# A change to a kernel

A Trainium2 kernel in raw Bass. Each change is traced through the code before it is run; then its result is given, and at the end why.

## The inputs

The reference program's inputs, by name, type and shape:

~~~text
L0_attn_x: float32 [1, 2048, 128]
L0_attn_Wk: float32 [128, 128]
L0_attn_bk: float32 [128]
L0_attn_Wv: float32 [128, 128]
L0_attn_bv: float32 [128]
L0_attn_ln_g: float32 [128]
L0_attn_ln_b: float32 [128]
L0_attn_Wo: float32 [128, 128]
L0_attn_bo: float32 [128]
L0_ffn_Wqkv: float32 [6, 128, 3072]
L0_ffn_q_scale: float32 [6, 64]
L0_ffn_k_scale: float32 [6, 64]
L0_ffn_Wo: float32 [6, 1024, 128]
L0_ffn_ln_g: float32 [6, 128]
L0_ffn_ln_b: float32 [6, 128]
L0_ffn_W1: float32 [6, 128, 682]
L0_ffn_b1: float32 [6, 682]
L0_ffn_W2: float32 [6, 341, 128]
L0_ffn_b2: float32 [6, 128]
L0_c: float32 [1, 128]
L0_wmod: float32 [128, 768]
~~~

## The kernel

This version passes the check below. Parts that the changes do not touch are left out, as marked.

~~~python
import numpy as np
import concourse.bass as bass
from concourse import mybir
from contextlib import ExitStack
F32 = mybir.dt.float32
BF16 = mybir.dt.bfloat16
I32 = mybir.dt.int32
ALU = mybir.AluOpType
ACT = mybir.ActivationFunctionType
AX = mybir.AxisListType.X
N, D = 2048, 128
P = 128
NT = N // P
LAYERS, H, DH, W = 6, 16, 64, 32
HP = H // 2
NW = P // W
INNER = H * DH
DI = 341
# ... lines 19 to 24 stand in the diff
MASKED = -1e30
RSQRT_MAGIC = 0x5F3759DF
C_ID, C_TRI, C_ONE, C_AVG, C_CEN, C_MASK, C_MASK0 = 0, 128, 256, 384, 512, 640, 704
# ... lines 28 to 34 stand in the diff
A_MOD, A_T1, A_KV, A_CUM, A_T2, A_WO, A_T3, C_T = range(1, 9)
FREE = 1
NEWTON = 3
NORM_LINKS = 1 + 2 + 3 * NEWTON
PERM = [[0, 1, 2, 3], [1, 0, 3, 2], [2, 3, 0, 1], [3, 2, 1, 0]]
SIGN = [[1, 1, 1, 1], [-1, 1, -1, 1], [-1, 1, 1, -1], [-1, -1, 1, 1]]
def program(nc, x_d, cst_d, row_d, c_d, wmod_d, wkv_d, woa_d, tab_d, scl_d, wqkv_d, wo_d, w1_d, w2_d, prm_d,
            out_d):
    ctx = ExitStack()
    with ctx:
        def sb(name, shape, dt=F32):
            return ctx.enter_context(nc.sbuf_tensor(name, shape, dt))
        def sem(name):
            return ctx.enter_context(nc.semaphore(name))
        cst = sb("cst", [P, C_END])
# ... lines 50 to 54 left out
        xT = sb("xT", [P, 1 + N])
        wbuf = sb("wbuf", [P, 3 * INNER])
        wo = sb("wo", [P, HP, D])
        w1 = sb("w1", [P, 2 * DI])
        w2 = sb("w2", [P, 3, D])
        prm = sb("prm", [P, LAYERS, L_END])
        pl = sb("pl", [P, L_END])
# ... lines 62 to 64 left out
        xs = sb("xs", [P, P])
        sq = sb("sq", [P, 2 * INNER])
        tr = sb("tr", [P, 4, 2, 512])
        t1, t2 = (tr[:, 2 * j:2 * j + 2, :, :].rearrange("p a b n -> p (a b n)") for j in range(2))
        u = sb("u", [P, 2 * INNER])
        ss = sb("ss", [P, 2 * H])
        rn = sb("rn", [P, 2 * H])
        ra = sb("ra", [P, 2 * H])
        vs = sb("vs", [P, 2, HP * DH])
        vf = sb("vf", [P, 2, NW, HP * DH])
        qT = sb("qT", [P, HP, P])
        kT = sb("kT", [P, 2, HP, W + P])
        pr = sb("pr", [P, H, 2 * W])
        mx = sb("mx", [P, H])
        rs = sb("rs", [P, H])
        ri = sb("ri", [P, H])
        pT = sb("pT", [P, HP, P])
# ... lines 82 to 90 stand in the diff
        ps = ctx.enter_context(nc.psum_tensor("ps", [P, 8, 512], F32))
        v_scr = nc.dram_tensor("v_scratch", [W + N, 2 * HP * DH], F32, kind="Internal").ap()
        in_x, in_cst, in_vec, in_wa = sem("in_x"), sem("in_cst"), sem("in_vec"), sem("in_wa")
        in_tab, in_prm, zero_row = sem("in_tab"), sem("in_prm"), sem("zero_row")
        in_wqkv, in_wo, in_w12 = sem("in_wqkv"), sem("in_wo"), sem("in_w12")
        cleared, tabs_ready, masks_ready = sem("cleared"), sem("tabs_ready"), sem("masks_ready")
        a_dve, a_act, a_pe = sem("a_dve"), sem("a_act"), sem("a_pe")
        xs_ready, proj_done, v_evac = sem("xs_ready"), sem("proj_done"), sem("v_evac")
        v_stored, v_frames = sem("v_stored"), sem("v_frames")
        squared, rotated, added, sq_summed, link = sem("squared"), sem("rotated"), sem("added"), sem("sq_summed"), sem("link")
        q_normed, k_normed, q_trans, k_trans = sem("q_normed"), sem("k_normed"), sem("q_trans"), sem("k_trans")
        q_evac, k_evac, k_carried = sem("q_evac"), sem("k_evac"), sem("k_carried")
        scored, max_ready, shifted, exp_done = sem("scored"), sem("max_ready"), sem("shifted"), sem("exp_done")
        sum_ready, rsum_ready = sem("sum_ready"), sem("rsum_ready")
# ... lines 105 to 120 stand in the diff
            for s in (v_evac, k_normed, v_frames, av_done, y_done, proj_done, k_trans, scored, rotated, v_stored, sq_summed,
                      f_ag, f_y, shifted, x_added, o_normed, added, p_trans, o_trans, f_x):
                sp.sem_inc(s, FREE)
            sp.dma_start(x1[:, :, :], x_d.rearrange("(t p) d -> p t d", p=P)).then_inc(in_x, 16)
            sp.dma_start(cst[:, :], cst_d).then_inc(in_cst, 16)
            sp.dma_start(st[:, 0:1], c_d).then_inc(in_vec, 16)
            sp.dma_start(wo[:, 0:6, :], wmod_d.rearrange("p (a d) -> p a d", d=D)).then_inc(in_vec, 16)
            sp.dma_start(row[:, :], row_d.partition_broadcast(P)).then_inc(in_vec, 16)
            sp.dma_start(w1[:, 0:256], wkv_d).then_inc(in_wa, 16)
            sp.dma_start(w1[:, 256:384], woa_d).then_inc(in_wa, 16)
            sp.dma_start(scl[:, :, :], scl_d.partition_broadcast(P)).then_inc(in_tab, 16)
            sp.dma_start(tab[:, :, :], tab_d.rearrange("(t p) c -> p t c", p=P)).then_inc(in_tab, 16)
            sp.dma_start(prm[:, :, :], prm_d).then_inc(in_prm, 16)
            sp.wait_ge(cleared, 1)
# ... lines 135 to 162 stand in the diff
            sp.wait_ge(v_stored, LAYERS * NT * 16 + FREE)
            sp.wait_ge(v_frames, LAYERS * NT * 64 + FREE)
        @block.gpsimd
        def _(pool):
            pool.memset(vf[:, :, :, :], 0.0).then_inc(cleared, 1)
            pool.memset(kT[:, :, :, :], 0.0).then_inc(cleared, 1)
            pool.memset(xT[:, 0:1], 0.0).then_inc(cleared, 1)
            pool.wait_ge(in_cst, 16)
            pool.tensor_copy(identb[:, :], ident).then_inc(masks_ready, 1)
            for m, c in enumerate((C_MASK, C_MASK0)):
                pool.tensor_copy(maskb[:, m, :, :], cst[:, c:c + 2 * W].unsqueeze(1).broadcast_to([P, 8, 2 * W])).then_inc(masks_ready, 1)
            def finish_qk(g):
                pool.wait_ge(k_trans, g * 2 + FREE)
                uh = u[:, :].rearrange("p (j c h d) -> p j c h d", j=2, c=2, d=DH)
                th = tr[:, :, :, :].rearrange("p (j c) s (h d) -> p j c s h d", j=2, d=DH)
                for j in range(2):
                    pool.wait_ge(rotated, g * 4 + 2 * j + 2 + FREE)
                    for x in range(2):
                        lo, hi = slice(32 * x, 32 * x + 32), slice(32 - 32 * x, 64 - 32 * x)
                        pool.tensor_tensor(uh[:, j, :, :, lo], th[:, j, :, 0, :, lo], th[:, j, :, 1, :, hi], ALU.add).then_inc(added, 1)
                pool.wait_ge(link, g * NORM_LINKS + NORM_LINKS)
                for j, done in enumerate((q_normed, k_normed)):
                    pool.wait_ge(added, g * 4 + 2 * j + 2 + FREE)
# ... lines 186 to 199 stand in the diff
            def did(ins, sem_=a_act):
                step[0] += 1
                ins.then_inc(sem_, 1)
                return step[0]
            act.wait_ge(in_vec, 48)
            assert did(act.activation(st[:, 1:2], st[:, 0:1], ACT.Exp, scale=-1.0)) == AA_EXPC
            act.wait_ge(a_dve, AD_XC1)
            assert did(act.activation(tok(t2), tok(t1), ACT.Square)) == AA_SQ1
            act.wait_ge(a_pe, A_T1)
            assert did(act.activation(u[:, 0:N], ps[:, 0:4, :].rearrange("p b n -> p (b n)"), ACT.Copy)) == AA_HT
            act.wait_ge(a_dve, AD_KV)
            assert did(act.activation(sq[:, 0:N], t1[:, 0:N], ACT.Square)) == AA_KSQ
            act.wait_ge(a_pe, A_CUM)
# ... lines 213 to 222 left out
            def evac_v(g):
                act.wait_ge(v_stored, g * 16 + FREE)
                for a in range(2):
                    act.wait_ge(proj_done, g * 6 + a + 5 + FREE)
                    act.activation(vs[:, a, :], ps[:, V_BANK[a], :], ACT.Copy).then_inc(v_evac, 1)
            def squares(g, chunks):
                act.wait_ge(sq_summed, g + FREE)
                for c in chunks:
                    act.wait_ge(proj_done, g * 6 + c + 1 + FREE)
                    act.activation(sq[:, c * 512:c * 512 + 512], ps[:, QK_BANK[c], :], ACT.Square).then_inc(squared, 1)
            def probabilities(g):
                act.wait_ge(shifted, g + 1 + FREE)
                act.activation(pr[:, :, :], pr[:, :, :], ACT.Exp, scale=8.0).then_inc(exp_done, 1)
            def evac_p(g):
                act.wait_ge(av_done, g + FREE)
                for b in range(2):
                    act.wait_ge(p_trans, g * 2 + b + 1 + FREE)
                    act.activation(pT[:, 4 * b:4 * b + 4, :], bank(2 + b), ACT.Copy).then_inc(p_evac, 1)
            def evac_q(g):
                act.wait_ge(scored, g + FREE)
                act.activation(kT[:, :, :, 0:W], kT[:, :, :, P:P + W], ACT.Copy, scale=cst[:, C_KS:C_KS + 1]).then_inc(k_carried, 1)
                for b in range(2):
                    act.wait_ge(q_trans, g * 2 + b + 1)
                    act.activation(qT[:, 4 * b:4 * b + 4, :], bank(2 + b), ACT.Copy).then_inc(q_evac, 1)
            def evac_k(g, b):
                act.wait_ge(k_carried, g + 1)
                act.wait_ge(k_trans, g * 2 + b + 1 + FREE)
                for a in range(2):
                    r = slice(DH * a, DH * a + DH)
                    act.activation(kT[r, a, 4 * b:4 * b + 4, W:W + P], bank(b)[r], ACT.Copy).then_inc(k_evac, 1)
            def evac_o(g):
                act.wait_ge(y_done, g + FREE)
                for b in range(2):
                    act.wait_ge(o_trans, g * 2 + b + 1 + FREE)
# ... lines 257 to 269 stand in the diff
                    probabilities(g)
                    squares(g + 2, (2, 3))
                    evac_v(g + 2)
                    evac_p(g)
                    evac_q(g + 1)
# ... lines 275 to 308 stand in the diff
            def did(ins):
                step[0] += 1
                ins.then_inc(a_pe, 1)
                return step[0]
            def tile(b, t):
                return ps[:, b + t // 4, (t % 4) * P:(t % 4) * P + P]
            pe.wait_ge(a_dve, AD_SILU)
            for j in range(2):
                mm = pe.matmul(ps[:, 6 + j, 0:384], st2[:, 0:P], wo[:, 3 * j:3 * j + 3, :], start=True, stop=True)
            assert did(mm) == A_MOD
            pe.wait_ge(a_dve, AD_H)
            for t in range(NT):
                mm = pe.transpose(tile(0, t), tok(sq)[:, t, :], ident)
# ... lines 322 to 325 left out
            for t in range(NT):
                mm = pe.matmul(ps[:, t // 2, (t % 2) * 256:(t % 2) * 256 + 256], u[:, t * P:t * P + P], w1[:, 0:256], start=True, stop=True)
            assert did(mm) == A_KV
            pe.wait_ge(a_dve, AD_PRE)
            for t in range(NT):
                mm = pe.matmul(tile(0, t), cst[:, C_TRI:C_TRI + P], tok(u)[:, t, :], start=True, stop=(t == 0))
                if t:
                    mm = pe.matmul(tile(0, t), cst[:, C_ONE:C_ONE + P], pre[:, t, :], start=False, stop=True)
            assert did(mm) == A_CUM
            pe.wait_ge(a_dve, AD_N)
            for t in range(NT):
                mm = pe.transpose(tile(4, t), tok(u)[:, t, :], ident)
            assert did(mm) == A_T2
            pe.wait_ge(a_act, AA_NT)
            for t in range(NT):
                mm = pe.matmul(tile(0, t), t1[:, t * P:t * P + P], w1[:, 256:384], start=True, stop=True)
            assert did(mm) == A_WO
            pe.wait_ge(a_dve, AD_H2)
# ... lines 344 to 359 stand in the diff
                    mm = pe.transpose(ps[:, bk, j * P:j * P + P], src[:, (4 * b + j) * P:(4 * b + j + 1) * P], ident)
                mm.then_inc(done, 1)
            def transpose_qk(g, projected):
                pe.wait_ge(q_normed, g + 1)
                pe.wait_ge(v_evac, projected * 2 + FREE)
                for b in range(2):
                    transpose4(2 + b, u[:, 0:INNER], b, q_trans)
                pe.wait_ge(k_normed, g + 1 + FREE)
                pe.wait_ge(rotated, projected * 4 - 2 + FREE)
                for b in range(2):
                    transpose4(b, u[:, INNER:2 * INNER], b, k_trans)
            def scores(g, m):
                pe.wait_ge(k_evac, g * 4 + 4)
                pe.wait_ge(q_evac, g * 2 + 2)
                pe.wait_ge(shifted, g + FREE)
                for b in range(2):
                    bk = ps[:, 4 + b, :]
# ... lines 377 to 384 left out
            def transpose_p(g, projected):
                pe.wait_ge(exp_done, g + 1)
                pf = pr[:, :, :].rearrange("p h n -> p (h n)")
                for b in range(2):
                    pe.wait_ge(v_evac, projected * 2 - 1 + b + FREE)
                    transpose4(2 + b, pf, b, p_trans)
            def values(g, projected):
                pe.wait_ge(v_frames, g * 64 + 64 + FREE)
                pe.wait_ge(o_normed, g + FREE)
                for b in range(2):
                    pe.wait_ge(rotated, projected * 4 - 1 + b + FREE)
                    pe.wait_ge(p_evac, g * 2 + 1 + b)
                    for j in range(4):
                        hp = 4 * b + j
                        for w in range(NW):
                            last = pe.matmul(ps[W * w:W * w + W, 6 + b, j * P:j * P + P],
                                             pT[:, hp, W * w:W * w + W], vf[:, :, w, hp * DH:hp * DH + DH],
                                             start=True, stop=True)
                last.then_inc(av_done, 1)
            def transpose_o(g, transposed):
                pe.wait_ge(o_normed, g + 1 + FREE)
                for b in range(2):
                    pe.wait_ge(q_evac, transposed * 2 - 1 + b)
                    transpose4(2 + b, o, b, o_trans)
            def project_o(g, transposed):
                pe.wait_ge(k_evac, transposed * 4 - 2)
                pe.wait_ge(x_added, g + FREE)
                for k in range(HP):
# ... lines 413 to 483 stand in the diff
            assert did(mm) == C_T
        @block.vector
        def _(v):
            step = [0]
            def did(ins):
                step[0] += 1
                ins.then_inc(a_dve, 1)
                v.wait_ge(a_dve, step[0])
                return step[0]
            def rsqrt(y, s, a):
                yield lambda: v.tensor_scalar(a.bitcast(I32), s.bitcast(I32), 1, None, ALU.arith_shift_right)
                yield lambda: v.tensor_scalar(y.bitcast(I32), a.bitcast(I32), -1.0, float(RSQRT_MAGIC), ALU.mult, ALU.add)
                for _ in range(NEWTON):
                    yield lambda: v.scalar_tensor_tensor(a, y, -0.5, y, ALU.mult, ALU.mult)
                    yield lambda: v.tensor_tensor(a, a, s, ALU.mult)
                    yield lambda: v.scalar_tensor_tensor(y, a, 1.5, y, ALU.add, ALU.mult)
            def centre(dst, src):
                do = did
                do(v.tensor_reduce(st[:, 0:NT], src, AX, ALU.add))
                do(v.tensor_scalar(st[:, 0:NT], st[:, 0:NT], -1.0 / D, None, ALU.mult))
                return do(v.tensor_tensor(dst, src, st[:, 0:NT].unsqueeze(2).broadcast_to([P, NT, D]), ALU.add))
# ... lines 505 to 587 left out
            def stage(t, g):
                v.wait_ge(proj_done, g * 6 + FREE)
                v.tensor_scalar(xs[0:64, :], xT[0:64, bass.ds(t * P + 1, P)], 1.0, None, ALU.mult).then_inc(xs_ready, 1)
                v.tensor_scalar(xs[64:P, :], xT[64:P, bass.ds(t * P, P)], 1.0, None, ALU.mult).then_inc(xs_ready, 1)
# ... lines 592 to 599 left out
            def sum_squares(g):
                v.wait_ge(squared, g * 4 + 4)
                v.tensor_reduce(ss[:, :], sq[:, :].rearrange("p (h d) -> p h d", d=DH), AX, ALU.add).then_inc(sq_summed, 1)
            def inv_norms(g):
                v.wait_ge(sq_summed, g + 1 + FREE)
                v.wait_ge(k_normed, g + FREE)
                v.tensor_scalar(ss[:, :], ss[:, :], NORM_GUARD, None, ALU.max).then_inc(link, 1)
                for n, newton in enumerate(rsqrt(rn[:, :], ss[:, :], ra[:, :])):
                    v.wait_ge(link, g * NORM_LINKS + n + 1)
                    newton().then_inc(link, 1)
            def shift_by_max(g):
                v.wait_ge(scored, g + 1 + FREE)
                v.wait_ge(p_trans, g * 2 + FREE)
                s = ps[:, 4:6, :].rearrange("p b (h n) -> p (b h) n", n=2 * W)
                v.tensor_reduce(mx[:, :], s, AX, ALU.max).then_inc(max_ready, 1)
                v.wait_ge(max_ready, g + 1)
                v.tensor_tensor(pr[:, :, :], s, mx[:, :].unsqueeze(2).broadcast_to([P, H, 2 * W]), ALU.subtract).then_inc(shifted, 1)
            def inv_sums(g):
                v.wait_ge(exp_done, g + 1)
                v.tensor_reduce(rs[:, :], pr[:, :, :], AX, ALU.add).then_inc(sum_ready, 1)
                v.wait_ge(sum_ready, g + 1)
                v.reciprocal(ri[:, :], rs[:, :]).then_inc(rsum_ready, 1)
            def output(g):
                v.wait_ge(rsum_ready, g + 1)
                v.wait_ge(av_done, g + 1 + FREE)
                v.wait_ge(o_trans, g * 2 + FREE)
                a = ps[:, 6:8, :].rearrange("p b (h n) -> p (b h) n", n=DH)
                v.tensor_tensor(o.rearrange("p (h n) -> p h n", n=DH), a,
                                ri[:, :].unsqueeze(2).broadcast_to([P, H, DH]), ALU.mult).then_inc(o_normed, 1)
            def add_x(t, g):
                v.wait_ge(y_done, g + 1 + FREE)
                xt = xT[:, bass.ds(t * P + 1, P)]
# ... lines 632 to 648 stand in the diff
                    shift_by_max(g)
                    rotate(t + 2, g + 2)
                    inv_sums(g)
                    output(g)
# ... lines 653 to 696 stand in the diff
            n = did(v.tensor_tensor(x1[:, :, :], x1[:, :, :], tok(t1), ALU.add))
            assert n == C_OUT, n
def rotary_tables():
    f = np.float32
    half = np.arange(0, DH, 2, dtype=f)
    inv_freq = (f(1) / np.power(f(10000), half / f(DH))).astype(f)
    pos = np.arange(N, dtype=f)
    freqs = (pos[:, None] * inv_freq[None, :]).astype(f).astype(np.float64)
    base = ((half + f(0.4 * DH)) / f(1.4 * DH)).astype(np.float64)
    scale = base[None, :] ** ((np.arange(N) % P - P // 2) / (W // 2))[:, None]
# ... lines 707 to 736 left out
    qs, ks = a["L0_ffn_q_scale"], a["L0_ffn_k_scale"]
    w2 = np.zeros((LAYERS, 3 * P, D), f)
# ... lines 739 to 767 left out
~~~

## The check

Each version is built for the chip and then run in the instruction-level simulator with its race detector on. The run must end, and the outputs must be finite and agree with the reference within bounds. A version can fail by a data race, a semaphore race, a deadlock, NaN or inf, wrong values, a read of memory that it has not written, or a refusal by the build. The simulator fills memory that was never written with NaN and refuses most reads of bytes that still belong to an earlier tile. The race detector takes semaphore waits and drains, with what follows from them, as order. Queue order serves between TensorE's matmuls and transposes, except in the row-tile case below; on another engine it does not order a compute instruction's write after an earlier compute instruction's read, whatever the distance. It also counts as data races, when nothing orders them, two engines on one PSUM bank and 32-partition quadrant, reads included; two matmuls from different row tiles of one tiling mode into one bank and quadrant; and two Pool instructions in which different Q7 cores both read or both write the same 16 partitions, the cores being counted from each operand's start partition. A wait on an engine's compute instruction covers its earlier compute instructions. Most reads of SBUF or PSUM bytes last written under another tensor's name are refused, padding included.

## Change 1, to the kernel above

~~~diff
--- before.py
+++ after.py
@@ -19,6 +19,7 @@
 CH = 512
 NC_ = N // CH
 NQ = N * D // (P * 4)
+PARTS = [(0, NT - CH // P), (NT - CH // P, NT)]
 KT = [128, 128, DI - 256]
 LN_EPS = 1e-5
 NORM_GUARD = 1e-24
@@ -28,7 +29,9 @@
 C_KS, C_RSQ, C_EPS, C_END = 768, 769, 785, 786
 R_BKV, R_G, R_B, R_BO, R_END = 0, 256, 384, 512, 640
 L_G, L_B, L_B2, L_BA, L_BG, L_END = 0, 1, 2, 3, 6, 9
-GATE_BANK, A_BANK = [0, 1, 2], [3, 4, 5]
+GATE_BANK, A_BANK, Y_BANK = 4, 5, 3
+CENTRE_BANK, STD_BANK, STAT_BANK = [1, 4, 5, 1], [4, 6, 7, 2], 1
+STAT_ROW, STAT_BIAS = 128, 16
 QK_BANK, V_BANK = [0, 1, 6, 7], [2, 3]
 AD_SILU, AD_MOD, AD_XC1, AD_H, AD_KV, AD_PRE, AD_XC2, AD_N, AD_XC3, AD_H2, C_OUT = 4, 18, 21, 37, 40, 97, 129, 145, 152, 168, 170
 AA_EXPC, AA_SQ1, AA_HT, AA_KSQ, AA_MEM, AA_SQ2, AA_NT, AA_SQ3, A_XT = range(1, 10)
@@ -82,9 +85,12 @@
         od = sb("od", [P, 2 * INNER])
         o = od[:, 0:INNER]
         oT = od[:, INNER:2 * INNER].rearrange("p (k n) -> p k n", n=P)
-        st = sb("st", [P, 512])
-        st2 = sb("st2", [P, 512])
-        st3 = sb("st3", [P, 512])
+        fg = sb("fg", [P, 3, CH])
+        st, st2, st3 = (fg[:, j, :] for j in range(3))
+        fxn = sb("fxn", [P, NC_, CH])
+        fvar, frs, fra = (sb(n, [P, NT]) for n in ("fvar", "frs", "fra"))
+        frow = sb("frow", [P, 2, P])
+        b1 = sb("b1", [P, 2, 3])
         tok = lambda b: b[:, 0:N].rearrange("p (t d) -> p t d", d=D)
         h_keep = od[:, :]
         pre = xT[:, 1:1 + N].rearrange("p (t d) -> p t d", d=D)
@@ -105,16 +111,15 @@
         p_trans, p_evac, av_done, o_normed = sem("p_trans"), sem("p_evac"), sem("av_done"), sem("o_normed")
         o_trans, o_evac, y_done, x_added = sem("o_trans"), sem("o_evac"), sem("y_done"), sem("x_added")
         f_xs, f_cen, f_sq, f_var, f_cp = sem("f_xs"), sem("f_cen"), sem("f_sq"), sem("f_var"), sem("f_cp")
-        f_std, f_rstd, f_xn, f_aff, f_prm = sem("f_std"), sem("f_rstd"), sem("f_xn"), sem("f_aff"), sem("f_prm")
+        f_link, f_bsum, f_bias, f_rows, f_rowcopy = sem("f_link"), sem("f_bsum"), sem("f_bias"), sem("f_rows"), sem("f_rowcopy")
+        f_std, f_bc, f_xn, f_prm = sem("f_std"), sem("f_bc"), sem("f_xn"), sem("f_prm")
         f_gate, f_a, f_gelu, f_ag, f_y, f_x = sem("f_gate"), sem("f_a"), sem("f_gelu"), sem("f_ag"), sem("f_y"), sem("f_x")
         out_done = sem("out_done")
         ident = cst[:, C_ID:C_ID + P]
         block = ctx.enter_context(nc.Block())
         fxs = sq[:, 0:N].rearrange("p (c n) -> p c n", n=CH)
         fsq = t1[:, 0:N].rearrange("p (c n) -> p c n", n=CH)
-        fxc = t2[:, 0:N].rearrange("p (c n) -> p c n", n=CH)
-        fg = u[:, 0:3 * CH].rearrange("p (k n) -> p k n", n=CH)
-        avg = cst[:, C_AVG:C_AVG + P]
+        avg = cst[:, C_AVG:C_AVG + 1]
         cen = cst[:, C_CEN:C_CEN + P]
         @block.sync
         def _(sp):
@@ -135,28 +140,41 @@
             sp.dma_start(v_scr[0:W, :], vf[0:W, 0, 0:2, :].rearrange("p w n -> p (w n)")).then_inc(zero_row, 16)
             sp.wait_ge(zero_row, 16)
             sp.wait_ge(a_pe, A_MOD)
-            with sp.Fori(0, LAYERS) as L:
-                rows, n_proj, n_y, n_xs = (sp.snap(x) for x in (L * P, L * (6 * NT) + FREE, L * NT + FREE, L * (2 * NT) + 2))
+            snap = lambda x: x if isinstance(x, int) else sp.snap(x)
+            def load_attention(L):
+                rows, n_proj, n_y = (snap(x) for x in (L * P, L * (6 * NT) + FREE, L * NT + FREE))
                 sp.wait_ge(proj_done, n_proj)
                 sp.dma_start(wbuf[:, :], wqkv_d[bass.ds(rows, P), :]).then_inc(in_wqkv, 16)
                 sp.wait_ge(y_done, n_y)
                 sp.dma_start(wo[:, :, :], wo_d[bass.ds(rows, P), :].rearrange("p (k d) -> p k d", d=D)).then_inc(in_wo, 16)
-                sp.wait_ge(xs_ready, n_xs)
+            def load_ffn(L):
+                rows, n_f = snap(L * P), snap(L * NC_ + FREE)
+                sp.wait_ge(f_y, n_f)
                 sp.dma_start(w1[:, :], w1_d[bass.ds(rows, P), :]).then_inc(in_w12, 16)
                 sp.dma_start(w2[:, :, :], w2_d[bass.ds(rows, P), :].rearrange("p (k d) -> p k d", d=D)).then_inc(in_w12, 16)
-                with sp.Fori(0, NT) as t:
-                    g = L * NT + t
-                    even, odd, n_v, n_fr, n_st, n_av = (sp.snap(x) for x in (t * P, t * P + W, g * 2 + 2 + FREE, g * 64 + FREE, g * 16 + 16 + FREE, g + FREE))
-                    sp.wait_ge(v_frames, n_fr)
-                    sp.wait_ge(v_evac, n_v)
-                    sp.dma_start(v_scr[bass.ds(odd, P), :], vs[:, :, :].rearrange("p a n -> p (a n)")).then_inc(v_stored, 16)
-                    sp.wait_ge(av_done, n_av)
-                    sp.wait_ge(v_stored, n_st)
-                    for a in range(2):
-                        for w, first in enumerate((even, odd)):
-                            src = v_scr[bass.ds(first, P), a * HP * DH:(a + 1) * HP * DH]
-                            sp.dma_start(vf[DH * a:DH * a + DH, a, w:NW:2, :],
-                                         src.rearrange("(w p) n -> p w n", p=2 * W)).then_inc(v_frames, 16)
+            def move_v(t, g):
+                even, odd, n_v, n_fr, n_st, n_av = (snap(x) for x in (t * P, t * P + W, g * 2 + 2 + FREE, g * 64 + FREE, g * 16 + 16 + FREE, g + FREE))
+                sp.wait_ge(v_frames, n_fr)
+                sp.wait_ge(v_evac, n_v)
+                sp.dma_start(v_scr[bass.ds(odd, P), :], vs[:, :, :].rearrange("p a n -> p (a n)")).then_inc(v_stored, 16)
+                sp.wait_ge(av_done, n_av)
+                sp.wait_ge(v_stored, n_st)
+                for a in range(2):
+                    for w, first in enumerate((even, odd)):
+                        src = v_scr[bass.ds(first, P), a * HP * DH:(a + 1) * HP * DH]
+                        sp.dma_start(vf[DH * a:DH * a + DH, a, w:NW:2, :],
+                                     src.rearrange("(w p) n -> p w n", p=2 * W)).then_inc(v_frames, 16)
+            load_attention(0)
+            sp.wait_ge(a_pe, A_WO)
+            def layer(L):
+                move_v(0, L * NT)
+                load_ffn(L)
+                with sp.Fori(1, NT) as t:
+                    move_v(t, L * NT + t)
+            with sp.Fori(0, LAYERS - 1) as L:
+                layer(L)
+                load_attention(L + 1)
+            layer(LAYERS - 1)
             sp.wait_ge(a_dve, C_OUT)
             sp.dma_start(out_d.rearrange("(t p) d -> p t d", p=P), x1[:, :, :]).then_inc(out_done, 16)
             sp.wait_ge(out_done, 16)
@@ -186,14 +204,19 @@
                     x = u[:, j * INNER:(j + 1) * INNER].rearrange("p (h d) -> p h d", d=DH)
                     pool.tensor_tensor(x, x, rn[:, j * H:(j + 1) * H].unsqueeze(2).broadcast_to([P, H, DH]), ALU.mult).then_inc(done, 1)
             pool.wait_ge(in_tab, 32)
-            with pool.Fori(0, LAYERS) as L:
+            def first_tiles(L):
                 pool.wait_ge(rotated, L * (4 * NT) + FREE)
                 pool.tensor_tensor(tabl[:, :, :], tab[:, :, :],
                                    scl[:, bass.ds(L, 1), :].broadcast_to([P, NT, 4 * DH]), ALU.mult).then_inc(tabs_ready, 1)
                 finish_qk(L * NT)
                 finish_qk(L * NT + 1)
-                with pool.Fori(0, NT - 2) as t:
-                    finish_qk(L * NT + t + 2)
+            first_tiles(0)
+            with pool.Fori(0, LAYERS - 1) as L:
+                with pool.Fori(2, NT) as t:
+                    finish_qk(L * NT + t)
+                first_tiles(L + 1)
+            with pool.Fori(2, NT) as t:
+                finish_qk((LAYERS - 1) * NT + t)
         @block.scalar
         def _(act):
             step = [0]
@@ -257,13 +280,20 @@
                     act.activation(oT[:, 4 * b:4 * b + 4, :], bank(2 + b), ACT.Copy).then_inc(o_evac, 1)
             def bank(b):
                 return ps[:, b, :].rearrange("p (a n) -> p a n", n=P)
-            with act.Fori(0, LAYERS) as L:
-                for t in range(2):
-                    squares(L * NT + t, range(4))
-                    evac_v(L * NT + t)
-                evac_q(L * NT)
-                evac_k(L * NT, 0)
-                evac_k(L * NT, 1)
+            def centred(L, c):
+                act.wait_ge(f_cen, L * NC_ + c + 1)
+                act.wait_ge(f_prm, L + 1)
+                act.activation(fxn[:, c, :], ps[:, CENTRE_BANK[c], :], ACT.Copy, scale=pl[:, L_G:L_G + 1]).then_inc(f_cp, 1)
+                act.activation(fsq[:, c, :], ps[:, CENTRE_BANK[c], :], ACT.Square).then_inc(f_sq, 1)
+            def gates(L, c):
+                act.wait_ge(f_bias, L * 2 + 2)
+                act.wait_ge(f_ag, L * (3 * NC_) + 3 * c + FREE)
+                act.wait_ge(f_y, L * NC_ + c + FREE)
+                for k in range(3):
+                    act.wait_ge(f_gate, L * (3 * NC_) + 3 * c + k + 1)
+                    act.activation(fg[0:KT[k], k, :], ps[0:KT[k], GATE_BANK, :], ACT.Gelu,
+                                   bias=b1[0:KT[k], 1, k:k + 1]).then_inc(f_gelu, 1)
+            def layer(L, more):
                 with act.Fori(0, NT - 2) as t:
                     g = L * NT + t
                     squares(g + 2, (0, 1))
@@ -275,34 +305,44 @@
                     evac_k(g + 1, 0)
                     evac_o(g)
                     evac_k(g + 1, 1)
-                for t in (NT - 2, NT - 1):
-                    g = L * NT + t
-                    probabilities(g)
-                    evac_p(g)
-                    if t < NT - 1:
-                        evac_q(g + 1)
-                        evac_k(g + 1, 0)
-                    evac_o(g)
-                    if t < NT - 1:
-                        evac_k(g + 1, 1)
-                def square(c):
-                    act.wait_ge(f_cen, L * NC_ + c + 1)
-                    act.activation(fsq[:, c, :], ps[:, c % 2, :], ACT.Square).then_inc(f_sq, 1)
-                def deviation(c):
-                    act.wait_ge(f_var, L * NC_ + c + 1)
-                    act.activation(fsq[:, c, :], ps[:, 2 + c % 2, :], ACT.Sqrt, bias=cst[:, C_EPS:C_EPS + 1]).then_inc(f_std, 1)
-                square(0)
-                for c in range(NC_):
-                    if c + 1 < NC_:
-                        square(c + 1)
-                    deviation(c)
-                for c in range(NC_):
-                    act.wait_ge(f_ag, L * (3 * NC_) + 3 * c + FREE)
-                    act.wait_ge(f_y, L * NC_ + c + FREE)
-                    for k in range(3):
-                        act.wait_ge(f_gate, L * (3 * NC_) + 3 * c + k + 1)
-                        act.activation(fg[0:KT[k], k, :], ps[0:KT[k], GATE_BANK[k], :], ACT.Gelu,
-                                       bias=pl[0:KT[k], L_BG + k:L_BG + k + 1]).then_inc(f_gelu, 1)
+                g = L * NT + NT - 1
+                probabilities(g - 1)
+                evac_p(g - 1)
+                evac_q(g)
+                evac_k(g, 0)
+                evac_o(g - 1)
+                evac_k(g, 1)
+                centred(L, 0)
+                probabilities(g)
+                centred(L, 1)
+                evac_p(g)
+                centred(L, 2)
+                evac_o(g)
+                centred(L, 3)
+                n = (L + 1) * NT
+                gates(L, 0)
+                gates(L, 1)
+                if more:
+                    squares(n, range(4))
+                    evac_v(n)
+                gates(L, 2)
+                if more:
+                    squares(n + 1, range(4))
+                    evac_v(n + 1)
+                gates(L, 3)
+                if more:
+                    evac_q(n)
+                    evac_k(n, 0)
+                    evac_k(n, 1)
+            for t in range(2):
+                squares(t, range(4))
+                evac_v(t)
+            evac_q(0)
+            evac_k(0, 0)
+            evac_k(0, 1)
+            with act.Fori(0, LAYERS - 1) as L:
+                layer(L, True)
+            layer(LAYERS - 1, False)
         @block.tensor
         def _(pe):
             step = [0]
@@ -344,16 +384,19 @@
             for t in range(NT):
                 mm = pe.transpose(tile(4, t), tok(t1)[:, t, :], ident)
             assert did(mm) == A_T3
-            def project(g, before):
-                pe.wait_ge(xs_ready, g * 2 + 2)
-                pe.wait_ge(x_added, before + FREE)
-                pe.wait_ge(rotated, g * 4 + FREE)
-                for c, bk in enumerate(QK_BANK + V_BANK):
+            def project(g, before, chunks, ffn_x):
+                if 0 in chunks:
+                    pe.wait_ge(xs_ready, g * 2 + 2)
+                    pe.wait_ge(x_added, before + FREE)
+                    pe.wait_ge(rotated, g * 4 + FREE)
+                for c in chunks:
                     if c == 2:
                         pe.wait_ge(o_normed, before + FREE)
                     if c == 4:
                         pe.wait_ge(v_evac, g * 2 + FREE)
-                    pe.matmul(ps[:, bk, :], xs[:, :], wbuf[:, c * 512:c * 512 + 512],
+                    if c == 5:
+                        pe.wait_ge(f_x, ffn_x + FREE)
+                    pe.matmul(ps[:, (QK_BANK + V_BANK)[c], :], xs[:, :], wbuf[:, c * 512:c * 512 + 512],
                               start=True, stop=True).then_inc(proj_done, 1)
             def transpose4(bk, src, b, done):
                 for j in range(4):
@@ -413,71 +456,132 @@
                     pe.wait_ge(o_evac, g * 2 + 1 + k // 4)
                     mm = pe.matmul(ps[:, 0, 0:P], wo[:, k, :], oT[:, k, :], start=(k == 0), stop=(k == HP - 1))
                 mm.then_inc(y_done, 1)
-            pe.wait_ge(masks_ready, 3)
-            with pe.Fori(0, LAYERS) as L:
-                pe.wait_ge(in_wqkv, L * 16 + 16)
-                pe.wait_ge(in_wo, L * 16 + 16)
-                project(L * NT, L * NT)
-                project(L * NT + 1, L * NT)
-                transpose_qk(L * NT, L * NT + 2)
-                scores(L * NT, 1)
+            def centre(L, c):
+                f = L * NC_ + c
+                pe.wait_ge(f_xs, f * 2 + 2)
+                pe.matmul(ps[:, CENTRE_BANK[c], :], cen, fxs[:, c, :], start=True, stop=True).then_inc(f_cen, 1)
+            def variance(L, c):
+                f = L * NC_ + c
+                pe.wait_ge(f_cp, f + 1)
+                pe.wait_ge(f_sq, f + 1)
+                for j in range(CH // P):
+                    t = 4 * c + j
+                    mm = pe.matmul(ps[:, STAT_BANK, t:t + 1], fsq[:, c, j * P:j * P + P], avg, start=True, stop=True)
+                mm.then_inc(f_var, 1)
+            def bias(L):
+                pe.wait_ge(in_w12, L * 32 + 32)
+                pe.wait_ge(f_prm, L + 1)
+                for h in range(2):
+                    for k in range(3):
+                        i, c0 = STAT_BIAS + 3 * h + k, DI * h + P * k
+                        mm = pe.matmul(ps[0:KT[k], STAT_BANK, i:i + 1], w1[:, c0:c0 + KT[k]], pl[:, L_B:L_B + 1], start=True, stop=True)
+                mm.then_inc(f_bsum, 1)
+            def std_rows(L, part):
+                lo, hi = PARTS[part]
+                pe.wait_ge(f_std, L * 2 + part + 1)
+                pe.wait_ge(f_bias, L * 2 + 2)
+                pe.transpose(ps[0:hi - lo, STAT_BANK, STAT_ROW:STAT_ROW + P], frs[:, lo:hi], ident).then_inc(f_rows, 1)
+            def std_everywhere(L, c):
+                part = int(c == NC_ - 1)
+                lo, hi = PARTS[part]
+                pe.wait_ge(f_rowcopy, L * 2 + part + 1)
+                for j in range(CH // P):
+                    t = 4 * c + j - lo
+                    mm = pe.matmul(ps[:, STD_BANK[c], j * P:j * P + P], ident[0:hi - lo, t:t + 1].broadcast_to([hi - lo, P]),
+                                   frow[0:hi - lo, part, :], start=True, stop=True)
+                mm.then_inc(f_bc, 1)
+            def gate_and_a(L, c, ks=range(3)):
+                f = L * NC_ + c
+                pe.wait_ge(f_xn, f + 1)
+                for k in ks:
+                    i = L * (3 * NC_) + 3 * c + k
+                    pe.wait_ge(f_gelu, i)
+                    pe.matmul(ps[0:KT[k], GATE_BANK, :], w1[:, DI + P * k:DI + P * k + KT[k]], fxn[:, c, :],
+                              start=True, stop=True).then_inc(f_gate, 1)
+                    pe.wait_ge(f_ag, i + FREE)
+                    pe.matmul(ps[0:KT[k], A_BANK, :], w1[:, P * k:P * k + KT[k]], fxn[:, c, :],
+                              start=True, stop=True).then_inc(f_a, 1)
+            def ffn_out(L, c):
+                pe.wait_ge(f_x, L * NC_ + c + FREE)
+                for k in range(3):
+                    pe.wait_ge(f_ag, L * (3 * NC_) + 3 * c + k + 1 + FREE)
+                    mm = pe.matmul(ps[:, Y_BANK, :], w2[0:KT[k], k, :], fg[0:KT[k], k, :], start=(k == 0), stop=(k == 2))
+                mm.then_inc(f_y, 1)
+            def layer(L, more):
                 with pe.Fori(0, NT - 2) as t:
                     g = L * NT + t
-                    project(g + 2, g)
+                    project(g + 2, g, range(6), L * NC_)
                     transpose_p(g, g + 3)
                     values(g, g + 3)
                     transpose_qk(g + 1, g + 3)
                     transpose_o(g, g + 2)
                     project_o(g, g + 2)
                     scores(g + 1, 0)
-                for t in (NT - 2, NT - 1):
-                    g, end = L * NT + t, L * NT + NT
-                    transpose_p(g, end)
-                    values(g, end)
-                    if t < NT - 1:
-                        transpose_qk(g + 1, end)
-                    transpose_o(g, end)
-                    project_o(g, end)
-                    if t < NT - 1:
-                        scores(g + 1, 0)
-                def centre(c):
-                    f = L * NC_ + c
-                    pe.wait_ge(f_xs, f * 2 + 2)
-                    if c >= 2:
-                        pe.wait_ge(f_cp, f - 1)
-                    pe.matmul(ps[:, c % 2, :], cen, fxs[:, c, :], start=True, stop=True).then_inc(f_cen, 1)
-                def variance(c):
-                    f = L * NC_ + c
-                    pe.wait_ge(f_sq, f + 1)
-                    if c >= 2:
-                        pe.wait_ge(f_std, f - 1)
-                    pe.matmul(ps[:, 2 + c % 2, :], avg, fsq[:, c, :], start=True, stop=True).then_inc(f_var, 1)
-                centre(0)
-                for c in range(NC_):
-                    if c + 1 < NC_:
-                        centre(c + 1)
-                    variance(c)
-                pe.wait_ge(f_cp, L * NC_ + NC_)
-                pe.wait_ge(f_std, L * NC_ + NC_)
-                pe.wait_ge(in_w12, L * 32 + 32)
-                for c in range(NC_):
-                    f = L * NC_ + c
-                    pe.wait_ge(f_aff, f + 1)
-                    for k in range(3):
-                        if c:
-                            pe.wait_ge(f_gelu, L * (3 * NC_) + 3 * c - 2 + k)
-                        pe.matmul(ps[0:KT[k], GATE_BANK[k], :], w1[:, DI + 128 * k:DI + 128 * k + KT[k]], fxs[:, c, :],
-                                  start=True, stop=True).then_inc(f_gate, 1)
-                        if c:
-                            pe.wait_ge(f_ag, L * (3 * NC_) + 3 * c - 2 + k + FREE)
-                        pe.matmul(ps[0:KT[k], A_BANK[k], :], w1[:, 128 * k:128 * k + KT[k]], fxs[:, c, :],
-                                  start=True, stop=True).then_inc(f_a, 1)
-                    if c >= 2:
-                        pe.wait_ge(f_x, f - 1 + FREE)
-                    for k in range(3):
-                        pe.wait_ge(f_ag, L * (3 * NC_) + 3 * c + k + 1 + FREE)
-                        mm = pe.matmul(ps[:, 6 + c % 2, :], w2[0:KT[k], k, :], fg[0:KT[k], k, :], start=(k == 0), stop=(k == 2))
-                    mm.then_inc(f_y, 1)
+                end = L * NT + NT
+                g = L * NT + NT - 1
+                transpose_p(g - 1, end)
+                values(g - 1, end)
+                transpose_qk(g, end)
+                transpose_o(g - 1, end)
+                project_o(g - 1, end)
+                scores(g, 0)
+                centre(L, 0)
+                pe.wait_ge(shifted, g + 1 + FREE)
+                centre(L, 1)
+                centre(L, 2)
+                transpose_p(g, end)
+                for c in range(NC_ - 1):
+                    variance(L, c)
+                bias(L)
+                values(g, end)
+                transpose_o(g, end)
+                std_rows(L, 0)
+                project_o(g, end)
+                std_everywhere(L, 0)
+                centre(L, NC_ - 1)
+                n = (L + 1) * NT
+                gate_and_a(L, 0, (0,))
+                std_everywhere(L, 1)
+                gate_and_a(L, 0, (1,))
+                std_everywhere(L, 2)
+                gate_and_a(L, 0, (2,))
+                variance(L, NC_ - 1)
+                ffn_out(L, 0)
+                std_rows(L, 1)
+                gate_and_a(L, 1, (0,))
+                std_everywhere(L, NC_ - 1)
+                gate_and_a(L, 1, (1, 2))
+                if more:
+                    pe.wait_ge(in_wqkv, L * 16 + 32)
+                    project(n, n, range(4), 0)
+                ffn_out(L, 1)
+                if more:
+                    project(n, n, (4, 5), L * NC_ + 2)
+                gate_and_a(L, 2)
+                if more:
+                    project(n + 1, n, range(4), 0)
+                    pe.wait_ge(v_evac, n * 2 + 2 + FREE)
+                ffn_out(L, 2)
+                if more:
+                    project(n + 1, n, (4, 5), L * NC_ + 3)
+                gate_and_a(L, 3)
+                if more:
+                    transpose_qk(n, n + 2)
+                    pe.wait_ge(q_evac, n * 2 + 2)
+                ffn_out(L, 3)
+                if more:
+                    pe.wait_ge(in_wo, L * 16 + 32)
+                    scores(n, 1)
+            pe.wait_ge(masks_ready, 3)
+            pe.wait_ge(in_wqkv, 16)
+            pe.wait_ge(in_wo, 16)
+            project(0, 0, range(6), 0)
+            project(1, 0, range(6), 0)
+            transpose_qk(0, 2)
+            scores(0, 1)
+            with pe.Fori(0, LAYERS - 1) as L:
+                layer(L, True)
+            layer(LAYERS - 1, False)
             pe.wait_ge(f_x, LAYERS * NC_ + FREE)
             for t in range(NT):
                 mm = pe.transpose(tile(0, t), xT[:, 1 + t * P:1 + t * P + P], ident)
@@ -632,17 +736,51 @@
                 v.tensor_tensor(xt, ps[:, 0, 0:P], xt, ALU.add).then_inc(x_added, 1)
             v.wait_ge(in_prm, 16)
             v.wait_ge(a_act, A_XT)
-            with v.Fori(0, LAYERS) as L:
+            def shift(L, c):
+                v.wait_ge(sq_summed, L * NT + NT + FREE)
+                v.wait_ge(x_added, L * NT + (c + 1) * (CH // P) + FREE)
+                v.tensor_copy(fxs[0:64, c, :], xT[0:64, 1 + c * CH:1 + c * CH + CH]).then_inc(f_xs, 1)
+                v.tensor_copy(fxs[64:P, c, :], xT[64:P, c * CH:c * CH + CH]).then_inc(f_xs, 1)
+            def inv_deviations(L, part):
+                lo, hi = PARTS[part]
+                n = (L * 2 + part) * NORM_LINKS
+                v.wait_ge(f_var, L * NC_ + (hi * P) // CH)
+                if part == 0:
+                    v.wait_ge(f_bsum, L + 1)
+                v.tensor_scalar(fvar[:, lo:hi], ps[:, STAT_BANK, lo:hi], 1.0, LN_EPS, ALU.mult, ALU.add).then_inc(f_link, 1)
+                steps = list(rsqrt(frs[:, lo:hi], fvar[:, lo:hi], fra[:, lo:hi]))
+                for i, newton in enumerate(steps):
+                    v.wait_ge(f_link, n + i + 1)
+                    ins = newton().then_inc(f_link if i + 1 < len(steps) else f_std, 1)
+            def copy_rows(L, part):
+                lo, hi = PARTS[part]
+                v.wait_ge(f_rows, L * 2 + part + 1)
+                v.tensor_copy(frow[0:hi - lo, part, :], ps[0:hi - lo, STAT_BANK, STAT_ROW:STAT_ROW + P]).then_inc(f_rowcopy, 1)
+            def biases(L):
+                v.wait_ge(f_bsum, L + 1)
+                own, more = pl[:, L_BA:L_BA + 6].rearrange("p (h k) -> p h k", k=3), ps[:, STAT_BANK, STAT_BIAS:STAT_BIAS + 6].rearrange("p (h k) -> p h k", k=3)
+                v.tensor_tensor(b1[:, :, 0:2], own[:, :, 0:2], more[:, :, 0:2], ALU.add).then_inc(f_bias, 1)
+                v.tensor_tensor(b1[0:KT[2], :, 2:3], own[0:KT[2], :, 2:3], more[0:KT[2], :, 2:3], ALU.add).then_inc(f_bias, 1)
+            def normalise_chunk(L, c):
+                f = L * NC_ + c
+                v.wait_ge(f_bc, f + 1)
+                v.wait_ge(f_cp, f + 1)
+                v.tensor_tensor(fxn[:, c, :], ps[:, STD_BANK[c], :], fxn[:, c, :], ALU.mult).then_inc(f_xn, 1)
+            def gated(L, c, ks=range(3)):
+                v.wait_ge(f_bias, L * 2 + 2)
+                for k in ks:
+                    i = L * (3 * NC_) + 3 * c + k + 1
+                    v.wait_ge(f_a, i)
+                    v.wait_ge(f_gelu, i)
+                    g_ = fg[0:KT[k], k, :]
+                    v.scalar_tensor_tensor(g_, ps[0:KT[k], A_BANK, :], b1[0:KT[k], 0, k:k + 1], g_, ALU.add, ALU.mult).then_inc(f_ag, 1)
+            def ffn_add_x(L, c):
+                v.wait_ge(f_y, L * NC_ + c + 1 + FREE)
+                xt = xT[:, 1 + c * CH:1 + c * CH + CH]
+                v.scalar_tensor_tensor(xt, ps[:, Y_BANK, :], pl[:, L_B2:L_B2 + 1], xt, ALU.add, ALU.add).then_inc(f_x, 1)
+            def layer(L, more):
                 v.wait_ge(f_x, L * NC_ + FREE)
                 v.tensor_copy(pl[:, :], prm[:, bass.ds(L, 1), :].rearrange("p a n -> p (a n)")).then_inc(f_prm, 1)
-                stage(0, L * NT)
-                v.wait_ge(tabs_ready, L + 1)
-                for t in range(2):
-                    if t:
-                        stage(t, L * NT + t)
-                    rotate(t, L * NT + t)
-                    sum_squares(L * NT + t)
-                    inv_norms(L * NT + t)
                 with v.Fori(0, NT - 2) as t:
                     g = L * NT + t
                     stage(t + 2, g + 2)
@@ -653,44 +791,65 @@
                     sum_squares(g + 2)
                     inv_norms(g + 2)
                     add_x(t, g)
-                for t in (NT - 2, NT - 1):
-                    g = L * NT + t
-                    shift_by_max(g)
-                    inv_sums(g)
-                    output(g)
-                    add_x(t, g)
-                v.wait_ge(x_added, L * NT + NT + FREE)
-                for c in range(NC_):
-                    v.tensor_copy(fxs[0:64, c, :], xT[0:64, 1 + c * CH:1 + c * CH + CH]).then_inc(f_xs, 1)
-                    v.tensor_copy(fxs[64:P, c, :], xT[64:P, c * CH:c * CH + CH]).then_inc(f_xs, 1)
-                for c in range(NC_):
-                    f = L * NC_ + c
-                    v.wait_ge(f_sq, f + 1)
-                    v.tensor_copy(fxc[:, c, :], ps[:, c % 2, :]).then_inc(f_cp, 1)
-                def normalise_chunk(c):
-                    f = L * NC_ + c
-                    v.wait_ge(f_std, f + 1)
-                    v.reciprocal(fsq[:, c, :], fsq[:, c, :]).then_inc(f_rstd, 1)
-                    v.wait_ge(f_rstd, f + 1)
-                    v.tensor_tensor(fxs[:, c, :], fxc[:, c, :], fsq[:, c, :], ALU.mult).then_inc(f_xn, 1)
-                    v.wait_ge(f_xn, f + 1)
-                    v.wait_ge(f_prm, L + 1)
-                    v.tensor_scalar(fxs[:, c, :], fxs[:, c, :], pl[:, L_G:L_G + 1], pl[:, L_B:L_B + 1], ALU.mult, ALU.add).then_inc(f_aff, 1)
-                normalise_chunk(0)
-                for c in range(NC_):
-                    f = L * NC_ + c
-                    if c + 1 < NC_:
-                        normalise_chunk(c + 1)
-                    for k in range(3):
-                        i = L * (3 * NC_) + 3 * c + k + 1
-                        v.wait_ge(f_a, i)
-                        v.wait_ge(f_gelu, i)
-                        g_ = fg[0:KT[k], k, :]
-                        v.scalar_tensor_tensor(g_, ps[0:KT[k], A_BANK[k], :], pl[0:KT[k], L_BA + k:L_BA + k + 1], g_,
-                                               ALU.add, ALU.mult).then_inc(f_ag, 1)
-                    v.wait_ge(f_y, f + 1 + FREE)
-                    xt = xT[:, 1 + c * CH:1 + c * CH + CH]
-                    v.scalar_tensor_tensor(xt, ps[:, 6 + c % 2, :], pl[:, L_B2:L_B2 + 1], xt, ALU.add, ALU.add).then_inc(f_x, 1)
+                g = L * NT + NT - 1
+                shift_by_max(g - 1)
+                for c in range(NC_ - 1):
+                    shift(L, c)
+                inv_sums(g - 1)
+                output(g - 1)
+                add_x(NT - 2, g - 1)
+                shift_by_max(g)
+                inv_sums(g)
+                inv_deviations(L, 0)
+                v.wait_ge(f_prm, L + 1)
+                biases(L)
+                output(g)
+                copy_rows(L, 0)
+                add_x(NT - 1, g)
+                shift(L, NC_ - 1)
+                n = (L + 1) * NT
+                normalise_chunk(L, 0)
+                gated(L, 0, (0,))
+                normalise_chunk(L, 1)
+                gated(L, 0, (1,))
+                normalise_chunk(L, 2)
+                gated(L, 0, (2,))
+                inv_deviations(L, 1)
+                ffn_add_x(L, 0)
+                copy_rows(L, 1)
+                if more:
+                    v.wait_ge(f_x, L * NC_ + 1 + FREE)
+                    stage(0, n)
+                    v.wait_ge(tabs_ready, L + 2)
+                gated(L, 1, (0,))
+                normalise_chunk(L, 3)
+                gated(L, 1, (1, 2))
+                if more:
+                    rotate(0, n)
+                ffn_add_x(L, 1)
+                if more:
+                    sum_squares(n)
+                    inv_norms(n)
+                    stage(1, n + 1)
+                gated(L, 2)
+                if more:
+                    rotate(1, n + 1)
+                ffn_add_x(L, 2)
+                gated(L, 3)
+                if more:
+                    sum_squares(n + 1)
+                    inv_norms(n + 1)
+                ffn_add_x(L, 3)
+            for t in range(2):
+                stage(t, t)
+                if not t:
+                    v.wait_ge(tabs_ready, 1)
+                rotate(t, t)
+                sum_squares(t)
+                inv_norms(t)
+            with v.Fori(0, LAYERS - 1) as L:
+                layer(L, True)
+            layer(LAYERS - 1, False)
             v.wait_ge(a_pe, C_T)
             y = ps[:, 0:4, :].rearrange("p b (t d) -> p (b t) d", d=D)
             did(v.tensor_tensor(tok(t1), y, over_tiles(gb), ALU.mult))
~~~

### Trace

1. Hunks in order.
 - Constants: PARTS = [(0,12),(12,16)]; GATE_BANK 4, A_BANK 5, Y_BANK 3; CENTRE_BANK [1,4,5,1], STD_BANK [4,6,7,2], STAT_BANK 1, with columns 0-15, 16-21 and 128-255.
 - Buffers: fg becomes its own tensor with st, st2, st3 as views; fxn, fvar, frs, fra, frow and b1 are new.
 - Semaphores: f_rstd and f_aff go; f_link, f_bsum, f_bias, f_rows, f_rowcopy and f_bc come. avg shrinks to one column.
 - SP: loads split into load_attention and load_ffn, move_v peeled for tile 0.
 - Pool: first_tiles of the next layer is rotated into the previous one.
 - ACT: centred and gates replace square and deviation; the next layer's first squares and evacuations sit between gates.
 - PE: project takes chunks; centre, variance, bias, std_rows, std_everywhere, gate_and_a and ffn_out are new or rewritten.
 - DVE: shift, inv_deviations, copy_rows, biases, normalise_chunk, gated and ffn_add_x, interleaved with stage and rotate.

2. New storage. Is every new buffer written before it is read, under its own name? fxn: ACT `fxn[:, c, :]` in centred, then DVE after `f_cp`, then PE after `f_xn`. fvar, frs, fra: the chain in inv_deviations. frow: copy_rows writes 12 or 4 rows, and std_everywhere reads the same `0:hi - lo`. b1: column 2 is written on 85 rows and read on `0:KT[k]` = 85. st views belong to fg, so the prologue bytes keep one name. Nothing is read early.

3. Operand shapes. variance: lhsT is [128 channels, 128 tokens], rhs is [128,1], so the output is [128 tokens, 1] at column t. std_rows: frs[:,0:12] transposes to 12 rows of bank 1, columns 128-255. std_everywhere for c=0: `ident[0:12, t:t+1]` broadcast over 128 columns times frow[0:12] selects row t for all partitions; for c=3, t - lo runs 0..3. Each is one closed group per output, so a `start=True` clearing the bank's written-bits loses no partial sum. The Trainium skill states that such a flag clears bits, not data.

4. Bank 1. Can centre(L,3) overwrite statistics still to be read? It waits `f_xs, f * 2 + 2` with f=3, that is 8, from shift(L,3), which DVE issues after inv_deviations(L,0), biases and copy_rows(L,0). A wait on that instruction covers those reads. variance(L,3) then waits `f_cp` and `f_sq` at 4, so ACT has left bank 1. centre(L,0) follows scores(g,0), whose `k_evac, g * 4 + 4` closes the ACT reads of banks 0 and 1. PE's std_rows write waits `f_bias, L * 2 + 2`, which closes the DVE read of the bias columns.

5. Banks 4 to 7 and 2, 3. centre(L,1) follows `pe.wait_ge(shifted, g + 1 + FREE)`, so DVE is out of banks 4 and 5. std_everywhere(L,0) writes 4 after variance(L,1) waited for ACT's two reads there. gate_and_a(L,0) writes 4 after `f_xn` = 1, DVE's read of it. Banks 6 and 7 wait through `o_normed, g + 1 + FREE` in transpose_o. Bank 3 passes from evac_o, through project_o's `o_evac`, to ffn_out. These accesses are ordered.

6. Overlaid SBUF. fxs is sq: shift waits `sq_summed, L * NT + NT + FREE`, 17 in layer 0. fsq is t1 inside tr: ACT writes it after its own evac_k(g,1), which needed k_trans, hence k_normed, hence Pool's reads of tr. shift(L,3) reads token 1535 before ffn_add_x(L,2) changes it, since PE's centre(L,3) waits for shift(L,3)'s `f_xs`, and ffn_add_x(L,2) waits for the `f_y` of PE's later ffn_out(L,2).

7. The first inverse deviation chain, by hand. In layer 0, part 0, n = 0. It waits `f_var` >= 0 + 12*128//512 = 3 and `f_bsum` >= 1. PE issues variance 0..2 and bias without needing this chain, so both arrive. The first tensor_scalar raises f_link to 1. `steps = list(rsqrt(...))` holds two seed operations and three per Newton round: 2 + 3*3 = 11. Step i=0 waits f_link >= 1 and raises it to 2; step 5 waits 6 and raises it to 7; step 9 waits 10 and raises it to 11; step 10 waits 11 and, since `i + 1 < len(steps)` is 11 < 11, false, increments f_std instead. f_link ends at 11.

8. The second chain. n = `(L * 2 + part) * NORM_LINKS`. `NORM_LINKS = 1 + 2 + 3 * NEWTON` = 12, so for layer 0, part 1, n = 12. Does DVE reach it? Before it come normalise_chunk 0..2 and gated(L,0,...). These need f_bc from std_everywhere 0..2, built on frow part 0, and f_a and f_gelu for chunk 0; none needs part 1. Its `f_var` >= 4 needs variance(L,3), which PE issues before ffn_out(L,0) and std_rows(L,1), after centre(L,3). So it is reached.
 The tensor_scalar raises f_link from 11 to 12. Step i=0 then executes `v.wait_ge(f_link, n + i + 1)`, a wait for 13. The increment that would give 13 is this step's own, behind the wait.

9. Could f_link hold one more from elsewhere? The FREE preload lists v_evac through f_x and names no f_link. The only `then_inc` on f_link are the two in inv_deviations; the name is new, so unchanged lines left out cannot use it. Does the older use of the constant agree? inv_norms puts all 12 increments on `link`, one from max and 11 from the steps, and 12 per g matches. The new chain sends its twelfth to f_std, so it yields 11 against a stride of 12.

10. What stops. DVE stands at the wait for 13. f_std stays at 1, so PE's std_rows(L,1) waiting `f_std, L * 2 + part + 1` = 2 never starts; before that, ffn_out(L,0) may run, but its f_y has no DVE consumer. ACT goes on to gates(L,1), whose f_gate comes only after std_rows(L,1). Every engine is then blocked in layer 0 whatever the timing.

11. Remaining places. stage(0,n) follows `f_x, L * NC_ + 1 + FREE`, so it uses the updated chunk 0. project c=5 waits f_x for bank 3, and c=4 comes after normalise_chunk(L,3) through ffn_out(L,1)'s f_ag wait, for bank 2. w1 is reloaded after `f_y, L * NC_ + FREE`; the prologue's use of w1 is closed by `a_pe, A_WO`. These appear ordered, but all but the loads lie beyond the stall.

12. Weighing. The examined memory accesses before the stall are closed by waits. The counting mismatch, 11 increments against a base of 12, is certain on every schedule and is met on the second call in layer 0. The forecast is a hang: DVE waiting for f_link 13 with the value fixed at 12.

Verdict before the run: it deadlocks (chance of passing: 3 in 100).

### Result

The version deadlocked.

~~~text
DeadlockException: Deadlock detected!
simulate(): machine quiescent with 9 timeline(s) still parked — deadlock:
  Core 0: DVE waits for an instruction of its own.
  The program has branches, so an instruction said to be still to come may never run.
  Core 0: DVE is stuck at I-3440 (TensorScalarPtr, kernel.py:598): f_link (Sem152) is 12 and must be >= 13. DVE I-3331 (TensorScalarPtr, kernel.py:750) adds 1 on each pass of its loop, and DVE is stuck in that loop at I-3440; 43 more instructions would add to it.
  Core 0: PL is stuck at I-389 (TensorTensor, kernel.py:200): rotated (Sem122) is 65 and must be >= 67. DVE I-3165 (TensorTensor, kernel.py:703) adds 1 on each pass of its loop, and DVE is stuck in that loop at I-3440; 15 more instructions would add to it.
  Core 0: SP is stuck at I-108 (DMACopy, kernel.py:159): v_evac (Sem118) is 33 and must be >= 35. ACT I-581 (Activation, kernel.py:250) adds 1 on each pass of its loop, and ACT is stuck in that loop at I-745; 7 more instructions would add to it.
  Core 0: ACT is stuck at I-745 (Activation, kernel.py:294): f_gate (Sem161) is 3 and must be >= 4. PE I-1823 (Matmult, kernel.py:499) adds 1 on each pass of its loop, and PE is stuck in that loop at I-1870; 23 more instructions would add to it.
  Core 0: PE is stuck at I-1870 (EventSemaphore
~~~

## Trying a fix

Steps 8 and 9 already found this. The DVE line is their stall: `f_link` is 12 and must be 13 at `v.wait_ge(f_link, n + i + 1)`, because a chain adds 11 to `f_link` but `n` strides by `NORM_LINKS`, 12. The stride must become 11; the 12 of `inv_norms` is right.

~~~diff
--- before.py
+++ after.py
@@ -744,5 +744,5 @@
             def inv_deviations(L, part):
                 lo, hi = PARTS[part]
-                n = (L * 2 + part) * NORM_LINKS
+                n = (L * 2 + part) * (NORM_LINKS - 1)
                 v.wait_ge(f_var, L * NC_ + (hi * P) // CH)
                 if part == 0:
~~~

The second chain starts at 11: its first operation makes `f_link` 12, its step 0 waits for 12, and step 10 waits for 22 before it raises `f_std` to 2. Every later chain fits the same stride. The risk lies in code never reached before: chunk 3, the next layer's `project` calls between the gates, and the handovers of banks 2 and 3. Recounting their waits showed no gap, so passing is likely, though left-out lines may hide one. Chance of passing: 84 in 100.

The patched version passed the check.

The pass confirms the recount: with 11 as the base per call, every second and later chain in all six layers gets its counts, and the code behind the stall also ran clean. The try counted chunk 3 as code never reached, which holds only for its later part: its shift, centring and variance had run before the stall, since the second chain passes its `f_var` wait only at 4. The patch cures the fault, adds no order and gives up nothing of the change. Raising `f_link` a twelfth time would have been another place, for instance by the last step, with `std_rows` waiting on `f_link` in place of `f_std`. The patched version was not run on a chip.

## Why change 1 failed

The rule comes from the code: the base per call of a chain of waits must equal the increments that one call makes on the waited semaphore. A larger base asks for increments that never come; a smaller one lets the waits of later calls pass before the step that they are meant to follow. `inv_norms` keeps the constant `NORM_LINKS` safely because all its increments go to `link`. In the printed code before the change that was the only chain measured by it; the LayerNorm path in the layers used `ACT.Sqrt` and a reciprocal.

A chip (not run) would hang too: the wait can never be met, and the Trainium skill on hangs, "Debugging Trainium Hangs", lists unsatisfiable semaphore waits among the usual causes.

The trace in hindsight. The forecast of a hang was right, and for the right cause. Steps 7 and 8 decided it.

Step 10 has two false phrases. The first is that ffn_out(L,0)'s "f_y has no DVE consumer". `ffn_add_x(L, 0)` does wait on f_y; it stands behind the stuck `inv_deviations(L, 1)`. The second is "Every engine is then blocked in layer 0": SP waits for v_evac 35, which is 16 * 2 + 2 + 1, in `move_v(0, L * NT)` of layer 1, and Pool waits for rotated 67 in `finish_qk` of tile 16, the first tile of layer 1. The rest of step 10 agrees with the message for ACT, which waits for f_gate 4 at value 3. PE's printed line is cut before its semaphore, so std_rows(L,1) there is likely. The failing run reached the second chain, settling the reachability question in step 8.

The patched version passed, so the places that step 11 left beyond the stall showed no fault either.

To carry over. When a chain of waits is copied and its last increment is moved to another semaphore, recount the increments per call and compare them with the base used for the second call, since the first call works with any stride.
